# Causal masking in the attention stage moved from PE mask matmuls to a VectorE masked row maximum and a Pool select on the exponentials

A Trainium2 kernel in raw Bass, reviewed for correctness before it was run.

## The reference

~~~python
import numpy as np
import jax
import jax.numpy as jnp
def _softmax(x, axis=-1):
    return jax.nn.softmax(x, axis=axis)
def _gelu(x):
    return jax.nn.gelu(x, approximate=True)
def _silu(x):
    return jax.nn.silu(x)
def _sigmoid(x):
    return jax.nn.sigmoid(x)
def _layernorm(x, axis=-1, eps=1e-05):
    m = jnp.mean(x, axis=axis, keepdims=True)
    v = jnp.var(x, axis=axis, keepdims=True)
    return (x - m) / jnp.sqrt(v + eps)
def _scatter_add(tgt, idx, src, axis=0):
    return tgt.at[idx].add(src)
def _segment_sum(src, seg, n):
    return jax.ops.segment_sum(src, seg, n)
kernel_name = 'mk_seq_postln_d1_jaxref_r4_69a562'
def setup_inputs(seed: int=0):
    np.random.seed(seed)
    _w = jnp.asarray
    def _L0_attn_setup():
        import jax, jax.numpy as jnp
        import numpy as np
        B, L, D = (2, 512, 256)
        H, HD = (16, 64)
        LD = 64
        key = jax.random.key(seed)
        ks = jax.random.split(key, 6)
        s = lambda fan_in: 1.0 / np.sqrt(fan_in)
        x_bld = jax.random.normal(ks[0], (B, L, D), dtype=jnp.float32)
        Wq = jax.random.normal(ks[1], (D, H, HD), dtype=jnp.float32) * s(D)
        Wkv_down = jax.random.normal(ks[2], (D, LD), dtype=jnp.float32) * s(D)
        Wk_up = jax.random.normal(ks[3], (LD, H, HD), dtype=jnp.float32) * s(LD)
        Wv_up = jax.random.normal(ks[4], (LD, H, HD), dtype=jnp.float32) * s(LD)
        Wout = jax.random.normal(ks[5], (H, HD, D), dtype=jnp.float32) * s(H * HD)
        return {'x_bld': x_bld, 'Wq': Wq, 'Wkv_down': Wkv_down, 'Wk_up': Wk_up, 'Wv_up': Wv_up, 'Wout': Wout}
    _L0_attn_in = _L0_attn_setup()
    def _L0_ffn_setup():
        import math
        import jax, jax.numpy as jnp
        import numpy as np
        CAPACITY_FACTOR = 1.25
        key = jax.random.key(seed)
        ks = jax.random.split(key, 5)
        B, S, H, F, E = (4, 1024, 256, 256, 32)
        scale_in = 1.0 / math.sqrt(H)
        scale_mid = 1.0 / math.sqrt(F)
        return {'x': jax.random.normal(ks[0], (B, S, H), dtype=jnp.float32), 'w_router': jax.random.normal(ks[1], (H, E), dtype=jnp.float32) * scale_in, 'w_gate': jax.random.normal(ks[2], (E, H, F), dtype=jnp.float32) * scale_in, 'w_up': jax.random.normal(ks[3], (E, H, F), dtype=jnp.float32) * scale_in, 'w_down': jax.random.normal(ks[4], (E, F, H), dtype=jnp.float32) * scale_mid}
    _L0_ffn_in = _L0_ffn_setup()
    _d = {'L0_attn_x_bld': _L0_attn_in['x_bld'], 'L0_attn_Wq': _L0_attn_in['Wq'], 'L0_attn_Wkv_down': _L0_attn_in['Wkv_down'], 'L0_attn_Wk_up': _L0_attn_in['Wk_up'], 'L0_attn_Wv_up': _L0_attn_in['Wv_up'], 'L0_attn_Wout': _L0_attn_in['Wout'], 'L0_ffn_w_router': _L0_ffn_in['w_router'], 'L0_ffn_w_gate': _L0_ffn_in['w_gate'], 'L0_ffn_w_up': _L0_ffn_in['w_up'], 'L0_ffn_w_down': _L0_ffn_in['w_down']}
    _x0 = _d['L0_attn_x_bld']
    _d['L0_attn_x_bld'] = jax.random.normal(jax.random.fold_in(jax.random.key(seed), 1), (8, 1024, 256), dtype=_x0.dtype)
    del _x0
    return _d
def reference(L0_attn_x_bld, L0_attn_Wq, L0_attn_Wkv_down, L0_attn_Wk_up, L0_attn_Wv_up, L0_attn_Wout, L0_ffn_w_router, L0_ffn_w_gate, L0_ffn_w_up, L0_ffn_w_down):
    def _L0_attn_ref(x_bld, Wq, Wkv_down, Wk_up, Wv_up, Wout):
        import jax, jax.numpy as jnp
        import numpy as np
        B, L, D = (2, 512, 256)
        H, HD = (16, 64)
        LD = 64
        q_blhd = jnp.einsum('bld,dhk->blhk', x_bld, Wq)
        latent_bll = jnp.einsum('bld,dc->blc', x_bld, Wkv_down)
        k_blhd = jnp.einsum('blc,chk->blhk', latent_bll, Wk_up)
        v_blhd = jnp.einsum('blc,chk->blhk', latent_bll, Wv_up)
        attn = jnp.einsum('bqhd,bkhd->bhqk', q_blhd, k_blhd) / jnp.sqrt(jnp.asarray(HD, dtype=x_bld.dtype))
        l = x_bld.shape[1]
        mask = (jnp.arange(l)[None, :] <= jnp.arange(l)[:, None])[None, None]
        neg_inf = jnp.finfo(attn.dtype).min
        attn = jax.nn.softmax(jnp.where(mask, attn, neg_inf), axis=-1)
        y_blhd = jnp.einsum('bhqk,bkhd->bqhd', attn, v_blhd)
        return jnp.einsum('bqhd,hdo->bqo', y_blhd, Wout)
    def _L0_ffn_ref(x, w_router, w_gate, w_up, w_down):
        import math
        import jax, jax.numpy as jnp
        import numpy as np
        CAPACITY_FACTOR = 1.25
        B, S, H = x.shape
        E = w_gate.shape[0]
        T = B * S
        C = int(math.ceil(CAPACITY_FACTOR * T / E))
        xt = x.reshape(T, H)
        logits = xt @ w_router
        probs = jax.nn.softmax(logits, axis=-1)
        top1 = jnp.argmax(probs, axis=-1)
        gate = jnp.take_along_axis(probs, top1[:, None], axis=1)[:, 0]
        onehot = jax.nn.one_hot(top1, E, dtype=jnp.int32)
        pos = jnp.cumsum(onehot, axis=0)[jnp.arange(T), top1] - 1
        accepted = pos < C
        slot = jnp.where(accepted, top1 * C + pos, E * C)
        buf = jnp.zeros((E * C + 1, H), dtype=x.dtype).at[slot].set(xt)
        buf = buf[:E * C].reshape(E, C, H)
        g = jnp.einsum('ech,ehf->ecf', buf, w_gate)
        u = jnp.einsum('ech,ehf->ecf', buf, w_up)
        y = jnp.einsum('ecf,efh->ech', jax.nn.silu(g) * u, w_down)
        out_tok = y.reshape(E * C, H)[jnp.clip(slot, 0, E * C - 1)]
        out_tok = jnp.where(accepted[:, None], out_tok * gate[:, None], 0.0)
        return (xt + out_tok).reshape(B, S, H)
    x = L0_attn_x_bld
    x = _layernorm(x + _L0_attn_ref(x, L0_attn_Wq, L0_attn_Wkv_down, L0_attn_Wk_up, L0_attn_Wv_up, L0_attn_Wout), axis=-1)
    x = _layernorm(x + _L0_ffn_ref(x, L0_ffn_w_router, L0_ffn_w_gate, L0_ffn_w_up, L0_ffn_w_down), axis=-1)
    return x
_drawn_inputs = setup_inputs
def setup_inputs(seed=0):
    import zlib
    import numpy as np
    out = dict(_drawn_inputs(seed))
    spreads = {}
    factors = {}
    for name, (base, spread) in spreads.items():
        noise = np.random.default_rng([zlib.crc32(name.encode()), seed]).standard_normal(out[name].shape)
        drawn = base * np.exp(spread * noise) if base else spread * noise
        out[name] = jnp.asarray(drawn.astype(out[name].dtype))
    for name, factor in factors.items():
        out[name] = (out[name] * factor).astype(out[name].dtype)
    return out
~~~

## The kernel before

This version passed the check below.

Parts that the change does not touch are left out, as marked.

~~~python
import math
from contextlib import ExitStack
import numpy as np
import concourse.bass as bass
from concourse import mybir
ALU = mybir.AluOpType
ACT = mybir.ActivationFunctionType
AX = mybir.AxisListType
F32 = mybir.dt.float32
F32R = mybir.dt.float32r
BF16 = mybir.dt.bfloat16
I32 = mybir.dt.int32
P = 128
BANK = 512
EPS = 1e-5
MASKED = -1e30
FAR = 2.0 ** 22
def build_layer(nc, x, Wq, Wkv, Wk_up, Wv_up, Wout, w_router, w_gate, w_up, w_down, out):
    B, L, D = x.shape
    _, H, HD = Wq.shape
    LD = Wkv.shape[1]
    E, _, F = w_gate.shape
    T = B * L
    C = int(math.ceil(1.25 * T / E))
    NT = L // P
    NPAIR = H // 2
    KD = D // P
    KF = F // P
    HPB = BANK // P
    assert HD == 64 and LD == 64 and KD == 2 and KF == 2 and NT == 8 and D == 256 and C <= BANK
    SLOTS = E * C
    W = D + 2
    GATE, TOKEN = D, D + 1
    BLOCKS = [(r, min(P, C - r)) for r in range(0, C, P)]
    NB = len(BLOCKS)
    AHEAD = 8
    assert E % AHEAD == 0
    PAIRS = B * NPAIR
    NSLOT = 12
    SLOT = [(0, j) for j in range(HPB)] + [(1, j) for j in range(NT)]
    first_query = lambda t: P * max(0, SLOT[t][1] - HPB * SLOT[t][0])
    on_diagonal = lambda t: SLOT[t][1] >= HPB * SLOT[t][0]
    UNITS = ([(h, i, 0) for i in range(HPB) for h in range(2)]
             + [(h, i, k) for i in range(HPB, NT) for h in range(2) for k in range(2)])
    NU = len(UNITS)
    UNITS_AT = [range(2 * t, 2 * t + 2) for t in range(NSLOT)]
    assert NU == 2 * NSLOT
    NPROBS = 6
    NHEADS = NPAIR + 1
    NADD = 11
    ADDS_OF = [2, 2, 3, 4, 5, 5, 6, 7, 8, 9, 10, 11]
    slots_x = nc.dram_tensor("slots_x", [SLOTS, W], F32, kind="Internal").ap()
    x_tiles = x.rearrange("b (t p) d -> b p t d", p=P)
    out_tiles = out.rearrange("b (t p) d -> b p t d", p=P)
    out_rows = out.rearrange("b l d -> (b l) d")
    with ExitStack() as ctx:
        def sb(name, shape, dt=F32, stack=ctx):
            return stack.enter_context(nc.sbuf_tensor(name, shape, dt))
        def sem(name):
            return ctx.enter_context(nc.semaphore(name))
        turned_ps = [ctx.enter_context(nc.psum_tensor(f"turned_ps{i}", [P, 2, BANK], F32)) for i in range(2)]
        row_ps = [ctx.enter_context(nc.psum_tensor(f"row_ps{i}", [P, BANK], F32)) for i in range(2)]
        value_ps = ctx.enter_context(nc.psum_tensor("value_ps", [P, BANK], F32))
        misc_ps = ctx.enter_context(nc.psum_tensor("misc_ps", [P, BANK], F32))
        ident = sb("ident", [P, P])
        stat6 = sb("stat6", [P, 16, 6])
        mean_var = sb("mean_var", [P, 16, 2])
        var_eps = sb("var_eps", [P, 16])
        rstd = sb("rstd", [P, 16])
        minus_half = sb("minus_half", [P, 16])
        attn = ExitStack()
        ident_bf = sb("ident_bf", [P, P], BF16, attn)
        future_bf = sb("future_bf", [P, P], BF16, attn)
        past_bf = sb("past_bf", [P, P], BF16, attn)
        before_bf = sb("before_bf", [P, P], BF16, attn)
        ones_bf = sb("ones_bf", [P, P], BF16, attn)
        ones_f = sb("ones_f", [P, LD], F32, attn)
        expert_m = sb("expert_m", [P, E], F32, attn)
        expert_i = sb("expert_i", [P, E], I32, attn)
        x_in = [sb(f"x_in{i}", [P, NT, D], F32, attn) for i in range(2)]
        xT_hi = sb("xT_hi", [P, KD, L], F32R, attn)
        xT_lo = sb("xT_lo", [P, KD, L], F32R, attn)
        lat_hi = [sb(f"lat_hi{i}", [P, L], F32R, attn) for i in range(2)]
        lat_lo = [sb(f"lat_lo{i}", [LD + 1, L], F32R, attn) for i in range(2)]
        lat_keys = [sb(f"lat_keys{i}", [P, NT, LD], F32, attn) for i in range(2)]
        fold_hi = sb("fold_hi", [P, KD, NPAIR * P], F32R, attn)
        fold_lo = sb("fold_lo", [P, KD, NPAIR * P], F32R, attn)
        fold_v = sb("fold_v", [P, NPAIR, D], F32, attn)
        q_hl = [sb(f"q_hl{i}", [P, 2, L], F32R, attn) for i in range(2)]
        q_max = sb("q_max", [LD + 1, 2, 2, BANK], F32R, attn)
        probs = sb("probs", [P, NPROBS, 2, BANK], F32, attn)
# ... lines 92 to 129 left out
        ZR = 2
# ... lines 131 to 141 left out
        tail.close()
        const_ready = sem("const_ready")
        w_loaded = sem("w_loaded")
        zeroed = sem("zeroed")
# ... lines 146 to 150 left out
        wkv_split = sem("wkv_split")
        fold_hi_done = sem("fold_hi_done")
        xT_hi_done = sem("xT_hi_done")
        lat_hi_done = sem("lat_hi_done")
        lat_full_done = sem("lat_full_done")
        q_hi_done = sem("q_hi_done")
        rows_full = sem("rows_full")
        max_done = sem("max_done")
        max_combined = sem("max_combined")
        q_max_loaded = [sem(f"q_max_loaded{c}") for c in range(2)]
        turned_full = sem("turned_full")
        exp_done = sem("exp_done")
        values_done = sem("values_done")
        value_free = sem("value_free")
        added = sem("added")
        sums_turned = sem("sums_turned")
        inverse_done = sem("inverse_done")
        inverse_rows = sem("inverse_rows")
        normalised = sem("normalised")
        dve_step = sem("dve_step")
        var_ready = sem("var_ready")
        rstd_ready = sem("rstd_ready")
        x1_ready = sem("x1_ready")
        alone_step = sem("alone_step")
        alone_scale = sem("alone_scale")
        alone_ready = sem("alone_ready")
        alone_stored = sem("alone_stored")
        logit_ready = sem("logit_ready")
        gate_exp = sem("gate_exp")
        onehot_ready = sem("onehot_ready")
        routed = sem("routed")
# ... lines 182 to 194 left out
        FIRST_USES = ([("wqT", c) for c in range(4)] + [("wkT", 0), ("wvT", 0)]
# ... lines 196 to 199 left out
        FIRST = {u: i for i, u in enumerate(FIRST_USES)}
        first_bank = lambda n: turned_ps[n // 2 % 2][:, n % 2, :]
        EARLY, LATE = {}, {}
        for gp in range(PAIRS):
            b, p = divmod(gp, NPAIR)
            late = {t: [] for t in range(NSLOT)}
            late[0].append(("maxT", gp, 1))
            if gp + 1 < PAIRS:
# ... lines 208 to 212 left out
            if gp + 2 < PAIRS:
                late[9 if p == NPAIR - 2 else 8].append(("q", gp + 2, 0))
            if b and p == 0:
                for i in range(NT):
# ... lines 217 to 232 left out
        LAST = B - 1
        ENDING = ([("sums", PAIRS - 1, 1)] + [("proj", LAST, i) for i in range(NT)]
                  + [("x1T", LAST, hf, kd) for hf in range(2) for kd in range(KD)] + [("logits", LAST), ("pos", LAST)])
        MISC_USES = [("maxT", 0, 0)]
# ... lines 237 to 240 left out
        MISC = {u: i for i, u in enumerate(MISC_USES)}
# ... lines 242 to 258 left out
        NCONST = 18
        block = ctx.enter_context(nc.Block())
        @block.sync
        def _(sp):
# ... lines 263 to 269 left out
            for b in range(2):
                sp.dma_start(x_in[b][:, :, :], x_tiles[b]).then_inc(x_loaded[b], 16)
            sp.wait_ge(const_ready, 2)
            zero_view = slots_x.rearrange("(n r p) w -> n p r w", r=ZR, p=P)
            for n in range(zero_view.shape[0]):
                sp.dma_start(zero_view[n], zero_rows).then_inc(zeroed, 16)
            def load_q_max(gp, c):
                cols = slice(c * BANK, (c + 1) * BANK)
                sp.wait_ge(q_hi_done, 2 * gp + c + 1)
                for h in range(2):
                    sp.dma_start(q_max[0:LD, c, h, :].bitcast(F32), q_hl[gp % 2][h * LD:(h + 1) * LD, h, cols].bitcast(F32)
                                 ).then_inc(q_max_loaded[c], 16)
                wait_emptied(sp, ("maxT", gp, c))
# ... lines 283 to 285 left out
            for gp in range(PAIRS):
                b, p = divmod(gp, NPAIR)
                if gp:
                    sp.wait_ge(turned_full, NSLOT * gp)
                load_q_max(gp, 1)
                if gp + 1 < PAIRS:
                    sp.wait_ge(turned_full, NSLOT * gp + HPB)
                    load_q_max(gp + 1, 0)
                if b and p == 2:
# ... lines 295 to 311 left out
                    sp.dma_start(ex_x[0:nr, k, n, :], slots_x[e * C + r0:e * C + r0 + nr, :]).then_inc(ex_loaded[k], 16)
            for e in range(E):
                if e >= AHEAD:
                    sp.wait_ge(ex_sent[e % 4], 16 * NB * ((e - AHEAD) // 4 + 1))
                load_expert(e)
            for k in range(4):
                sp.wait_ge(ex_sent[k], 16 * NB * (E // 4))
        @block.gpsimd
        def _(pool):
            nc.gpsimd.memset(zero_rows[:, :, 0:TOKEN], 0.0).then_inc(const_ready, 1)
            nc.gpsimd.memset(zero_rows[:, :, TOKEN:W].bitcast(I32), int(FAR)).then_inc(const_ready, 1)
            nc.gpsimd.memset(mean_var[:, :, :], 0.0).then_inc(const_ready, 1)
            nc.gpsimd.iota(token_i[:, :], [[P, NT]], base=0, channel_multiplier=1).then_inc(const_ready, 1)
            nc.gpsimd.memset(earlier[:, :, :], 0.0).then_inc(const_ready, 1)
            nc.gpsimd.memset(ident[:, :], 0.0).then_inc(const_ready, 1)
            nc.gpsimd.memset(future_bf[:, :], 0.0).then_inc(const_ready, 1)
            nc.gpsimd.memset(past_bf[:, :], 0.0).then_inc(const_ready, 1)
            nc.gpsimd.memset(before_bf[:, :], 1.0).then_inc(const_ready, 1)
            nc.gpsimd.memset(ones_bf[:, :], 1.0).then_inc(const_ready, 1)
            nc.gpsimd.memset(minus_half[:, :], -0.5).then_inc(const_ready, 1)
            nc.gpsimd.iota(expert_i[:, :], [[1, E]], base=-E, channel_multiplier=0).then_inc(const_ready, 1)
            pool.wait_ge(const_ready, 12)
            nc.gpsimd.affine_select(out=ident[:, :], in_=ident[:, :], pattern=[[-1, P]], compare_op=ALU.not_equal,
                                    fill=1.0, base=0, channel_multiplier=1).then_inc(const_ready, 1)
            nc.gpsimd.affine_select(out=future_bf[:, :], in_=future_bf[:, :], pattern=[[-1, P]], compare_op=ALU.is_ge,
                                    fill=MASKED, base=0, channel_multiplier=1).then_inc(const_ready, 1)
            nc.gpsimd.affine_select(out=past_bf[:, :], in_=past_bf[:, :], pattern=[[1, P]], compare_op=ALU.is_ge,
                                    fill=MASKED, base=0, channel_multiplier=-1).then_inc(const_ready, 1)
            nc.gpsimd.affine_select(out=before_bf[:, :], in_=before_bf[:, :], pattern=[[1, P]], compare_op=ALU.is_gt,
                                    fill=0.0, base=0, channel_multiplier=-1).then_inc(const_ready, 1)
            nc.gpsimd.tensor_copy(expert_m[:, :], expert_i[:, :]).then_inc(const_ready, 1)
            nc.gpsimd.tensor_copy(token_f[:, :], token_i[:, :]).then_inc(const_ready, 1)
            nc.gpsimd.memset(ones_f[:, :], 1.0)
            pool.wait_ge(const_ready, NCONST)
            nc.gpsimd.tensor_copy(ident_bf[:, :], ident[:, :]).then_inc(const_ready, 1)
            pool.wait_ge(w_loaded, 16 * 7)
            nc.gpsimd.tensor_copy(wkv_hi[:, :, :], wkv2[:, :, :]).then_inc(wkv_split, 1)
            pool.wait_ge(wkv_split, 1)
            nc.gpsimd.tensor_tensor(wkv_lo[:, :, :], wkv2[:, :, :], wkv_hi[:, :, :].bitcast(F32), ALU.subtract
                                    ).then_inc(wkv_split, 1)
            pool.wait_ge(zeroed, 16 * (SLOTS // (ZR * P)))
            def add_probs(gp, t):
                c, j = SLOT[t]
                n = gp * NSLOT + t
                now = probs[:, n % NPROBS]
                q0 = first_query(t)
                pool.wait_ge(exp_done, n + 1)
                if c == 0 and j == 0:
                    if gp:
                        pool.wait_ge(misc_full, MISC["sums", gp - 1, 0] + 1)
                    nc.gpsimd.tensor_copy(sums[0][:, :, 0:P], now[:, :, 0:P]).then_inc(added, 1)
                elif j == 1:
                    if c == 1 and gp:
                        pool.wait_ge(misc_full, MISC["sums", gp - 1, 1] + 1)
                    before = probs[:, (n - 1) % NPROBS]
                    nc.gpsimd.tensor_tensor(sums[c][:, :, q0:BANK], before[:, :, q0:BANK], now[:, :, q0:BANK], ALU.add
                                            ).then_inc(added, 1)
                elif j > 1:
                    pool.wait_ge(added, gp * NADD + ADDS_OF[t] - 1)
                    nc.gpsimd.tensor_tensor(sums[c][:, :, q0:BANK], sums[c][:, :, q0:BANK], now[:, :, q0:BANK], ALU.add
                                            ).then_inc(added, 1)
            def divide(gp, c):
                dst = headsT[:, gp % NHEADS, c * BANK:(c + 1) * BANK]
                pool.wait_ge(value_free, 2 * gp + c + 1)
                pool.wait_ge(inverse_rows, 2 * gp + c + 1)
                nc.gpsimd.tensor_tensor(dst, dst, rinv_rows[c][:, :], ALU.mult).then_inc(normalised, 1)
            def roots(b, hf):
                tiles = slice(hf * HPB, (hf + 1) * HPB)
                pool.wait_ge(var_ready, b * 2 + hf + 1)
                nc.gpsimd.tensor_tensor(rstd[:, tiles], var_eps[:, tiles], minus_half[:, tiles], ALU.pow
                                        ).then_inc(rstd_ready, 1)
                pool.wait_ge(rstd_ready, b * 2 + hf + 1)
                nc.gpsimd.tensor_tensor(alone[:, 0, tiles], rstd[:, tiles], rstd[:, tiles], ALU.mult
                                        ).then_inc(alone_step, 1)
                pool.wait_ge(alone_step, b * 6 + hf * 3 + 1)
                nc.gpsimd.tensor_tensor(alone[:, 0, tiles], alone[:, 0, tiles], mean_var[:, tiles, 1], ALU.mult
                                        ).then_inc(alone_step, 1)
                pool.wait_ge(alone_step, b * 6 + hf * 3 + 2)
                nc.gpsimd.tensor_scalar(alone[:, 1, tiles], alone[:, 0, tiles], EPS / 4, None, ALU.add
                                        ).then_inc(alone_step, 1)
                pool.wait_ge(alone_step, b * 6 + hf * 3 + 3)
                nc.gpsimd.tensor_tensor(alone[:, 2, tiles], alone[:, 1, tiles], minus_half[:, tiles], ALU.pow
                                        ).then_inc(alone_scale, 1)
            def send(b, i):
                pool.wait_ge(send_ready, b + 1)
                nc.gpsimd.indirect_dma_start(
                    out=slots_x, out_offset=bass.IndirectOffsetOnAxis(ap=send_idx[:, i:i + 1], axis=0),
                    in_=x1[:, i, :], in_offset=None, bounds_check=SLOTS - 1, oob_is_err=False).then_inc(sent, 16)
            for gp in range(PAIRS):
                b, p = divmod(gp, NPAIR)
                for t in range(NSLOT):
                    add_probs(gp, t)
                    if gp and t == 4:
# ... lines 405 to 414 left out
            for i in range(NT):
                send(LAST, i)
            pool.wait_ge(sent, 16 * NT * B)
            pool.wait_ge(alone_stored, 16 * B)
            def root(e):
                part = slice(e % 4 * NB, (e % 4 + 1) * NB)
                pool.wait_ge(var_ready, 2 * B + e + 1)
                nc.gpsimd.tensor_tensor(rstd[:, part], var_eps[:, part], minus_half[:, part], ALU.pow
                                        ).then_inc(rstd_ready, 1)
                pool.wait_ge(rstd_ready, 2 * B + e + 1)
                nc.gpsimd.tensor_tensor(shift[:, part], neg_mean[:, part], rstd[:, part], ALU.mult
                                        ).then_inc(shift_ready, 1)
            def send_back(e):
                pool.wait_ge(ex_o_ready, e + 1)
                for n, (r0, nr) in enumerate(BLOCKS):
                    nc.gpsimd.indirect_dma_start(
# ... lines 431 to 442 left out
        def _(pe):
# ... lines 444 to 452 left out
            def full_of(use):
                return first_full if use in FIRST else misc_full
            pe.wait_ge(const_ready, NCONST + 1)
            pe.wait_ge(w_loaded, 16 * 7)
            for c in range(4):
# ... lines 458 to 480 left out
            for h in range(2):
                rows = slice(h * HD, (h + 1) * HD)
                for c in range(4):
                    bank = take(("V", h, c))
                    for j in (2 * c, 2 * c + 1):
                        mm = nc.tensor.matmul(bank[rows, (j % 2) * D:(j % 2 + 1) * D], wvT[rows, j * LD:(j + 1) * LD],
                                              wout_in[rows, j, :], start=True, stop=True)
                    mm.then_inc(first_full, 1)
            def product(bank, w_hi, w_lo, hf):
                passes = [(w, x, kd) for w, x in ((w_hi, xT_hi), (w_lo, xT_hi), (w_hi, xT_lo)) for kd in range(KD)]
                for n, (w, x, kd) in enumerate(passes):
                    mm = nc.tensor.matmul(bank, w[:, kd, :], x[:, kd, hf * BANK:(hf + 1) * BANK],
                                          start=(n == 0), stop=(n == len(passes) - 1))
                return mm
            def turn_x(b, c):
# ... lines 496 to 499 left out
                for k in range(HPB):
                    mm = nc.tensor.transpose(bank[:, k * P:(k + 1) * P], x_in[b % 2][:, t0 + k, kd * P:(kd + 1) * P],
                                             ident[:, :])
                mm.then_inc(full_of(use), 1)
# ... lines 504 to 509 left out
            def turn_latents(b):
# ... lines 511 to 513 left out
                for j in range(NT):
                    mm = nc.tensor.transpose(bank[:, j * LD:(j + 1) * LD], lat_full[:, j * P:(j + 1) * P], ident[0:LD, 0:LD])
                mm.then_inc(full_of(use), 1)
            def project_q(gp, hf):
# ... lines 518 to 522 left out
                bank = take(use)
                w = slice(p * P, (p + 1) * P)
                product(bank, fold_hi[:, :, w], fold_lo[:, :, w], hf).then_inc(full_of(use), 1)
            def row_scores(gp, u):
                h, i, k = UNITS[u]
                n = gp * NU + u
                b = gp // NPAIR
                if u in (0, 2 * HPB):
                    wait_emptied(pe, ("q", gp, u // (2 * HPB)))
                    if gp % NPAIR == 0:
                        wait_emptied(pe, ("lat", b, u // (2 * HPB)))
                if n >= 2:
                    pe.wait_ge(max_done, n - 1)
                k0, k1 = k * BANK, min((i + 1) * P, (k + 1) * BANK)
                dst = row_ps[n % 2]
                last = k1 == (i + 1) * P
                mm = nc.tensor.matmul(dst[:, 0:k1 - k0], q_hl[gp % 2][:, h, i * P:(i + 1) * P], lat_hi[b % 2][:, k0:k1],
                                      start=True, stop=not last)
                if last:
                    mm = nc.tensor.matmul(dst[:, k1 - k0 - P:k1 - k0], ident_bf[:, :], future_bf[:, :], start=False, stop=True)
                mm.then_inc(rows_full, 1)
            def turn_max(gp, c):
                use = ("maxT", gp, c)
                bank = take(use)
                if c == 0:
                    pe.wait_ge(max_done, gp * NU + 2 * HPB)
                else:
                    pe.wait_ge(max_combined, gp + 1)
                nc.tensor.transpose(bank[0:NT, 0:P], neg_max[c][:, :], ident[:, :]).then_inc(misc_full, 1)
            def turned_scores(gp, t):
                n = gp * NSLOT + t
                c, j = SLOT[t]
                b = gp // NPAIR
                if n >= 2:
                    pe.wait_ge(exp_done, n - 1)
                q0 = first_query(t)
                keys = slice(j * P, (j + 1) * P)
                cols = slice(c * BANK + q0, (c + 1) * BANK)
                for h in range(2):
                    dst = turned_ps[n % 2][:, h, q0:BANK]
                    nc.tensor.matmul(dst, lat_hi[b % 2][:, keys], q_hl[gp % 2][:, h, cols], start=True, stop=False)
                    if on_diagonal(t):
                        nc.tensor.matmul(turned_ps[n % 2][:, h, q0:q0 + P], ident_bf[:, :], past_bf[:, :],
                                         start=False, stop=False)
                    if h == 0 and j == 0:
                        pe.wait_ge(q_max_loaded[c], 48 * (gp + 1))
                    mm = nc.tensor.matmul(dst, lat_lo[b % 2][:, keys], q_max[:, c, h, q0:BANK], start=False, stop=True)
                mm.then_inc(turned_full, 1)
            def values(n0):
                for n in (n0, n0 + 1):
                    gp, t = divmod(n, NSLOT)
                    c, j = SLOT[t]
                    b = gp // NPAIR
                    if j == 0:
                        if 2 * gp + c:
                            pe.wait_ge(value_free, 2 * gp + c)
                        if gp % NPAIR == 0 and c == 0:
                            wait_emptied(pe, ("keys", b))
                    if n == n0:
                        pe.wait_ge(exp_done, n0 + 2)
                    q0 = first_query(t)
                    for h in range(2):
                        mm = nc.tensor.matmul(value_ps[h * LD:(h + 1) * LD, q0:BANK], lat_keys[b % 2][:, j, :],
                                              probs[:, n % NPROBS, h, q0:BANK], start=(j == 0),
                                              stop=(j == HPB * (c + 1) - 1))
                mm.then_inc(values_done, 1)
            def total(gp, c):
                bank = take(("sums", gp, c))
                pe.wait_ge(added, gp * NADD + (HPB if c == 0 else NADD))
                for h in range(2):
                    mm = nc.tensor.matmul(bank[h * LD:(h + 1) * LD, :], ones_f[:, :], sums[c][:, h, :], start=True, stop=True)
                mm.then_inc(misc_full, 1)
            def project_out(b, i):
                bank = take(("proj", b, i))
                if i % HPB == 0:
                    pe.wait_ge(normalised, 2 * (NPAIR * (b + 1) - 1) + i // HPB + 1)
                for j in range(NPAIR):
                    mm = nc.tensor.matmul(bank[:, 0:D], headsT[:, (NPAIR * b + j) % NHEADS, i * P:(i + 1) * P], fold_v[:, j, :],
                                          start=(j == 0), stop=(j == NPAIR - 1))
                mm.then_inc(misc_full, 1)
            def turn_x1(b, hf, kd):
                bank = take(("x1T", b, hf, kd))
                pe.wait_ge(x1_ready, b * 2 + hf + 1)
                for k in range(HPB):
                    mm = nc.tensor.transpose(bank[:, k * P:(k + 1) * P], x1[:, hf * HPB + k, kd * P:(kd + 1) * P], ident[:, :])
                mm.then_inc(misc_full, 1)
            def route(b):
                bank = take(("logits", b))
                for i in range(NT):
                    for kd in range(KD):
                        mm = nc.tensor.matmul(bank[:, i * E:(i + 1) * E], x1T[:, kd, i * P:(i + 1) * P],
                                              wr[:, kd, :], start=(kd == 0), stop=(kd == KD - 1))
                mm.then_inc(misc_full, 1)
            def count(b):
                bank = take(("pos", b))
                pe.wait_ge(onehot_ready, b + 1)
                nc.tensor.matmul(bank[:, 0:NT * E], before_bf[:, :], onehot[:, :, :].rearrange("p t e -> p (t e)"),
                                 start=True, stop=False)
                for d in range(1, NT):
                    nc.tensor.matmul(bank[:, d * E:NT * E], ones_bf[:, :],
                                     onehot[:, 0:NT - d, :].rearrange("p t e -> p (t e)"), start=False, stop=False)
                nc.tensor.matmul(bank[:, 0:NT * E], ones_bf[:, :], earlier[:, :, :].rearrange("p t e -> p (t e)"),
                                 start=False, stop=True).then_inc(misc_full, 1)
            STAGES = {"xT": turn_x, "lat": make_latents, "keys": turn_latents, "q": project_q, "maxT": turn_max,
                      "sums": total, "proj": project_out, "x1T": turn_x1, "logits": route, "pos": count}
# ... lines 628 to 702 left out
        def _(act):
            for name, dst in (("wkT", wkT), ("wvT", wvT)):
                use = (name, 0)
                bank = wait_full(act, use)
                nc.scalar.copy(dst, bank).then_inc(free_of(use), 1)
            for h in range(2):
                for kd in range(KD):
# ... lines 710 to 723 left out
            def high_latents(b, hf):
                cols = slice(hf * BANK, (hf + 1) * BANK)
                bank = wait_full(act, ("lat", b, hf))
                nc.scalar.copy(lat_hi[b % 2][:, cols], bank).then_inc(lat_hi_done, 1)
                nc.scalar.copy(lat_full[:, cols], bank[0:LD, :]).then_inc(lat_full_done, 1)
            def high_q(gp, hf):
                cols = slice(hf * BANK, (hf + 1) * BANK)
                bank = wait_full(act, ("q", gp, hf))
                nc.scalar.copy(q_hl[gp % 2][0:LD, 0, cols], bank[0:LD, :])
                nc.scalar.copy(q_hl[gp % 2][LD:, 1, cols], bank[LD:, :]).then_inc(q_hi_done, 1)
            def copy_x1T(b, hf, kd):
                use = ("x1T", b, hf, kd)
                bank = wait_full(act, use)
                nc.scalar.copy(x1T[:, kd, hf * BANK:(hf + 1) * BANK], bank).then_inc(free_of(use), 1)
            STAGES = {"xT": high_x, "lat": high_latents, "q": high_q, "x1T": copy_x1T}
            def exponentials(gp, t):
# ... lines 740 to 742 left out
                if n >= NPROBS:
                    before = n - NPROBS
                    act.wait_ge(values_done, before // 2 + 1)
                    act.wait_ge(added, before // NSLOT * NADD + ADDS_OF[before % NSLOT])
                nc.scalar.activation(probs[:, n % NPROBS, :, q0:BANK], turned_ps[n % 2][:, :, q0:BANK], ACT.Exp
                                     ).then_inc(exp_done, 1)
            def copy_heads(gp, c):
                if gp >= NHEADS and gp % NPAIR == 1 and c == 0:
                    act.wait_ge(misc_full, MISC["proj", gp // NPAIR - 1, NT - 1] + 1)
                last = gp * NSLOT + (HPB - 1 if c == 0 else NSLOT - 1)
                act.wait_ge(values_done, last // 2 + 1)
                nc.scalar.copy(headsT[:, gp % NHEADS, c * BANK:(c + 1) * BANK], value_ps[:, :]).then_inc(value_free, 1)
            def pass_alone(b, i):
# ... lines 756 to 758 left out
                if i == NT - 1:
                    ins.then_inc(alone_ready, 1)
            def gate_exponentials(b):
                act.wait_ge(logit_ready, b + 1)
# ... lines 763 to 793 left out
            def activate(e):
                for f in range(KF):
                    act.wait_ge(ex_g_full, e * KF + f + 1)
                    nc.scalar.activation(ex_s[:, e % 4, f, :], turned_ps[f][:, 0, 0:C], ACT.Silu).then_inc(ex_s_ready, 1)
            def normalise_out(e):
                act.wait_ge(shift_ready, e + 1)
                for n, (r0, nr) in enumerate(BLOCKS):
                    k = e % 4 * NB + n
                    last = nc.scalar.activation(ex_y[0:nr, e % 4, n, :], ex_y[0:nr, e % 4, n, :], ACT.Identity,
                                                bias=shift[0:nr, k:k + 1], scale=rstd[0:nr, k:k + 1])
                last.then_inc(ex_o_ready, 1)
            for e in range(0, E, 2):
                for u in range(2):
# ... lines 807 to 813 left out
        def _(dve):
            steps = [0]
            def step(ins):
                steps[0] += 1
                ins.then_inc(dve_step, 1)
            def settle():
                dve.wait_ge(dve_step, steps[0])
# ... lines 821 to 826 left out
            for h in range(2):
                for kd in range(KD):
                    use = ("A", h, kd)
                    part = lambda w: w[:, kd, :].rearrange("p (j h c) -> p j h c", h=2, c=LD)[:, :, h, :]
                    dve.wait_ge(fold_hi_done, h * KD + kd + 1)
                    bank = wait_full(dve, use)
# ... lines 833 to 842 left out
            def low_latents(b, hf):
# ... lines 844 to 847 left out
                cols = slice(hf * BANK, (hf + 1) * BANK)
                nc.vector.tensor_tensor(lat_lo[b % 2][0:LD, cols], bank[0:LD, :], lat_hi[b % 2][0:LD, cols].bitcast(F32),
                                        ALU.subtract).then_inc(free_of(use), 1)
            def copy_keys(b):
# ... lines 852 to 854 left out
            def low_q(gp, hf):
# ... lines 856 to 858 left out
                cols = slice(hf * BANK, (hf + 1) * BANK)
                q = q_hl[gp % 2]
                nc.vector.tensor_tensor(q[LD:, 0, cols], bank[0:LD, :], q[0:LD, 0, cols].bitcast(F32), ALU.subtract)
                nc.vector.tensor_tensor(q[0:LD, 1, cols], bank[LD:, :], q[LD:, 1, cols].bitcast(F32), ALU.subtract
                                        ).then_inc(free_of(use), 1)
            def row_max(gp, u):
                h, i, k = UNITS[u]
                n = gp * NU + u
                c = i // HPB
                width = min((i + 1) * P, (k + 1) * BANK) - k * BANK
                at = h * HPB + i % HPB
                if u in (0, 2 * HPB) and gp:
                    dve.wait_ge(misc_full, MISC["maxT", gp - 1, c] + 1)
                dst = neg_max[0][:, at:at + 1] if c == 0 else unit_max[:, at, k:k + 1]
                dve.wait_ge(rows_full, n + 1)
                ins = nc.vector.tensor_reduce(dst, row_ps[n % 2][:, 0:width], AX.X, ALU.max, negate=True)
                ins.then_inc(max_done, 1)
                if u == NU - 1:
                    dve.wait_ge(max_done, n + 1)
                    nc.vector.tensor_reduce(neg_max[1][:, :], unit_max[:, :, :], AX.X, ALU.min).then_inc(max_combined, 1)
            def copy_max(gp, c):
                use = ("maxT", gp, c)
                if gp:
                    dve.wait_ge(q_max_loaded[c], 48 * gp)
                bank = wait_full(dve, use)
                nc.vector.tensor_copy(max_rows[c][:, :], bank[0:NT, 0:P]).then_inc(misc_free, 1)
            def invert(gp, c):
                use = ("sums", gp, c)
                n = 2 * gp + c
                bank = wait_full(dve, use)
                nc.vector.transpose(sums_cols[:, :], bank).then_inc(misc_free, 1)
                wait_emptied(dve, use)
# ... lines 891 to 900 left out
            def add_x(b, i):
# ... lines 902 to 905 left out
                bank = wait_full(dve, use)
                nc.vector.tensor_tensor(x1[:, i, 0:D], bank[:, 0:D], x_in[b % 2][:, i, :], ALU.add).then_inc(misc_free, 1)
                if i % HPB:
                    statistics(b, i - 1)
                if i % HPB == HPB - 1:
                    statistics(b, i)
            def variance(b, hf):
                tiles = slice(hf * HPB, (hf + 1) * HPB)
                settle()
                for i in range(hf * HPB, (hf + 1) * HPB):
                    last = nc.vector.bn_aggr(mean_var[:, i, :], stat6[:, i, :])
                step(last)
                settle()
                nc.vector.tensor_scalar(var_eps[:, tiles], mean_var[:, tiles, 1], EPS, None, ALU.add).then_inc(var_ready, 1)
            def normalise(b, hf):
                dve.wait_ge(rstd_ready, b * 2 + hf + 1)
                for i in range(hf * HPB, (hf + 1) * HPB):
                    last = nc.vector.tensor_scalar(x1[:, i, 0:D], x1[:, i, 0:D], mean_var[:, i, 0:1], rstd[:, i:i + 1],
                                                   ALU.subtract, ALU.mult)
                last.then_inc(x1_ready, 1)
            over = lambda k: rt[:, k, :].unsqueeze(2).to_broadcast([P, NT, E])
            each = expert_m[:, :].unsqueeze(1).to_broadcast([P, NT, E])
# ... lines 928 to 942 left out
            def place(b):
# ... lines 944 to 965 left out
                settle()
                nc.vector.tensor_scalar(token_f[:, :], token_f[:, :], float(L), None, ALU.add).then_inc(routed, 1)
                nc.vector.tensor_copy(send_idx[:, :], rt[:, 8, :]).then_inc(send_ready, 1)
            STAGES = {"xT": low_x, "lat": low_latents, "keys": copy_keys, "q": low_q, "maxT": copy_max, "sums": invert,
# ... lines 970 to 1011 left out
            def add_to_rows(e):
# ... lines 1013 to 1015 left out
                for n, (r0, nr) in enumerate(BLOCKS):
# ... lines 1017 to 1019 left out
                    last = nc.vector.scalar_tensor_tensor(ex_y[0:nr, e % 4, n, :], ex_ring[2 + bank][0:nr, 0:D],
                                                          row[:, GATE:TOKEN], row[:, 0:D], ALU.mult, ALU.add)
                    last.then_inc(ex_y_free[bank], 1)
                for n, (r0, nr) in enumerate(BLOCKS):
                    bank, uses = y_use(e, n)
# ... lines 1025 to 1044 left out
_INS = ["L0_attn_x_bld", "L0_attn_Wq", "L0_attn_Wkv_down", "L0_attn_Wk_up", "L0_attn_Wv_up", "L0_attn_Wout",
        "L0_ffn_w_router", "L0_ffn_w_gate", "L0_ffn_w_up", "L0_ffn_w_down"]
_OUT = "layer_out"
def kernel(**inputs):
# ... lines 1049 to 1052 left out
    for name in _INS:
        a = np.ascontiguousarray(inputs[name])
        arrays["in_" + name] = a
        aps.append(nc.dram_tensor("in_" + name, a.shape, mybir.dt.from_np(a.dtype), kind="ExternalInput").ap())
    aps.append(nc.dram_tensor(_OUT, inputs["L0_attn_x_bld"].shape, F32, kind="ExternalOutput").ap())
# ... lines 1058 to 1061 left out
~~~

## The change

The change takes the bf16 mask matmuls off the tensor engine. The row maximum adds an fp32 triangle `future` while VectorE reduces the scores, using `tensor_tensor_reduce` with a negated minimum. The transposed scores are exponentiated unmasked, and Pool then zeroes the future half of each diagonal block in place with `affine_select`. A new semaphore, `kept`, makes the value matmuls wait for the zeroed block, and the row units are reordered so both heads of one key half are adjacent.

~~~diff
--- before.py
+++ after.py
@@ -40,12 +40,13 @@
     SLOT = [(0, j) for j in range(HPB)] + [(1, j) for j in range(NT)]
     first_query = lambda t: P * max(0, SLOT[t][1] - HPB * SLOT[t][0])
     on_diagonal = lambda t: SLOT[t][1] >= HPB * SLOT[t][0]
     UNITS = ([(h, i, 0) for i in range(HPB) for h in range(2)]
-             + [(h, i, k) for i in range(HPB, NT) for h in range(2) for k in range(2)])
+             + [(h, i, k) for i in range(HPB, NT) for k in range(2) for h in range(2)])
     NU = len(UNITS)
     UNITS_AT = [range(2 * t, 2 * t + 2) for t in range(NSLOT)]
     assert NU == 2 * NSLOT
+    kept_by = lambda n: n // NSLOT * NT + sum(on_diagonal(t) for t in range(n % NSLOT + 1))
     NPROBS = 6
     NHEADS = NPAIR + 1
     NADD = 11
     ADDS_OF = [2, 2, 3, 4, 5, 5, 6, 7, 8, 9, 10, 11]
@@ -69,10 +70,10 @@
         rstd = sb("rstd", [P, 16])
         minus_half = sb("minus_half", [P, 16])
         attn = ExitStack()
         ident_bf = sb("ident_bf", [P, P], BF16, attn)
-        future_bf = sb("future_bf", [P, P], BF16, attn)
-        past_bf = sb("past_bf", [P, P], BF16, attn)
+        future = sb("future", [P, BANK], F32, attn)
+        masked_row = sb("masked_row", [P, BANK], F32, attn)
         before_bf = sb("before_bf", [P, P], BF16, attn)
         ones_bf = sb("ones_bf", [P, P], BF16, attn)
         ones_f = sb("ones_f", [P, LD], F32, attn)
         expert_m = sb("expert_m", [P, E], F32, attn)
@@ -162,9 +163,9 @@
         exp_done = sem("exp_done")
         values_done = sem("values_done")
         value_free = sem("value_free")
         added = sem("added")
-        sums_turned = sem("sums_turned")
+        kept = sem("kept")
         inverse_done = sem("inverse_done")
         inverse_rows = sem("inverse_rows")
         normalised = sem("normalised")
         dve_step = sem("dve_step")
@@ -323,26 +324,25 @@
             nc.gpsimd.memset(mean_var[:, :, :], 0.0).then_inc(const_ready, 1)
             nc.gpsimd.iota(token_i[:, :], [[P, NT]], base=0, channel_multiplier=1).then_inc(const_ready, 1)
             nc.gpsimd.memset(earlier[:, :, :], 0.0).then_inc(const_ready, 1)
             nc.gpsimd.memset(ident[:, :], 0.0).then_inc(const_ready, 1)
-            nc.gpsimd.memset(future_bf[:, :], 0.0).then_inc(const_ready, 1)
-            nc.gpsimd.memset(past_bf[:, :], 0.0).then_inc(const_ready, 1)
+            nc.gpsimd.memset(future[:, :], 0.0).then_inc(const_ready, 1)
+            nc.gpsimd.memset(ones_f[:, :], 1.0).then_inc(const_ready, 1)
             nc.gpsimd.memset(before_bf[:, :], 1.0).then_inc(const_ready, 1)
             nc.gpsimd.memset(ones_bf[:, :], 1.0).then_inc(const_ready, 1)
             nc.gpsimd.memset(minus_half[:, :], -0.5).then_inc(const_ready, 1)
             nc.gpsimd.iota(expert_i[:, :], [[1, E]], base=-E, channel_multiplier=0).then_inc(const_ready, 1)
             pool.wait_ge(const_ready, 12)
             nc.gpsimd.affine_select(out=ident[:, :], in_=ident[:, :], pattern=[[-1, P]], compare_op=ALU.not_equal,
                                     fill=1.0, base=0, channel_multiplier=1).then_inc(const_ready, 1)
-            nc.gpsimd.affine_select(out=future_bf[:, :], in_=future_bf[:, :], pattern=[[-1, P]], compare_op=ALU.is_ge,
-                                    fill=MASKED, base=0, channel_multiplier=1).then_inc(const_ready, 1)
-            nc.gpsimd.affine_select(out=past_bf[:, :], in_=past_bf[:, :], pattern=[[1, P]], compare_op=ALU.is_ge,
-                                    fill=MASKED, base=0, channel_multiplier=-1).then_inc(const_ready, 1)
+            nc.gpsimd.affine_select(out=future[:, BANK - P:], in_=future[:, BANK - P:], pattern=[[-1, P]],
+                                    compare_op=ALU.is_ge, fill=MASKED, base=0, channel_multiplier=1
+                                    ).then_inc(const_ready, 1)
             nc.gpsimd.affine_select(out=before_bf[:, :], in_=before_bf[:, :], pattern=[[1, P]], compare_op=ALU.is_gt,
                                     fill=0.0, base=0, channel_multiplier=-1).then_inc(const_ready, 1)
             nc.gpsimd.tensor_copy(expert_m[:, :], expert_i[:, :]).then_inc(const_ready, 1)
             nc.gpsimd.tensor_copy(token_f[:, :], token_i[:, :]).then_inc(const_ready, 1)
-            nc.gpsimd.memset(ones_f[:, :], 1.0)
+            pool.sem_inc(const_ready, 1)
             pool.wait_ge(const_ready, NCONST)
             nc.gpsimd.tensor_copy(ident_bf[:, :], ident[:, :]).then_inc(const_ready, 1)
             pool.wait_ge(w_loaded, 16 * 7)
             nc.gpsimd.tensor_copy(wkv_hi[:, :, :], wkv2[:, :, :]).then_inc(wkv_split, 1)
@@ -355,8 +355,13 @@
                 n = gp * NSLOT + t
                 now = probs[:, n % NPROBS]
                 q0 = first_query(t)
                 pool.wait_ge(exp_done, n + 1)
+                if on_diagonal(t):
+                    nc.gpsimd.affine_select(out=now[:, :, q0:q0 + P], in_=now[:, :, q0:q0 + P], pattern=[[0, 2], [1, P]],
+                                            compare_op=ALU.is_ge, fill=0.0, base=0, channel_multiplier=-1
+                                            ).then_inc(kept, 1)
+                    pool.wait_ge(kept, kept_by(n))
                 if c == 0 and j == 0:
                     if gp:
                         pool.wait_ge(misc_full, MISC["sums", gp - 1, 0] + 1)
                     nc.gpsimd.tensor_copy(sums[0][:, :, 0:P], now[:, :, 0:P]).then_inc(added, 1)
@@ -534,14 +539,10 @@
                 if n >= 2:
                     pe.wait_ge(max_done, n - 1)
                 k0, k1 = k * BANK, min((i + 1) * P, (k + 1) * BANK)
                 dst = row_ps[n % 2]
-                last = k1 == (i + 1) * P
-                mm = nc.tensor.matmul(dst[:, 0:k1 - k0], q_hl[gp % 2][:, h, i * P:(i + 1) * P], lat_hi[b % 2][:, k0:k1],
-                                      start=True, stop=not last)
-                if last:
-                    mm = nc.tensor.matmul(dst[:, k1 - k0 - P:k1 - k0], ident_bf[:, :], future_bf[:, :], start=False, stop=True)
-                mm.then_inc(rows_full, 1)
+                nc.tensor.matmul(dst[:, 0:k1 - k0], q_hl[gp % 2][:, h, i * P:(i + 1) * P], lat_hi[b % 2][:, k0:k1],
+                                 start=True, stop=True).then_inc(rows_full, 1)
             def turn_max(gp, c):
                 use = ("maxT", gp, c)
                 bank = take(use)
                 if c == 0:
@@ -560,11 +561,8 @@
                 cols = slice(c * BANK + q0, (c + 1) * BANK)
                 for h in range(2):
                     dst = turned_ps[n % 2][:, h, q0:BANK]
                     nc.tensor.matmul(dst, lat_hi[b % 2][:, keys], q_hl[gp % 2][:, h, cols], start=True, stop=False)
-                    if on_diagonal(t):
-                        nc.tensor.matmul(turned_ps[n % 2][:, h, q0:q0 + P], ident_bf[:, :], past_bf[:, :],
-                                         start=False, stop=False)
                     if h == 0 and j == 0:
                         pe.wait_ge(q_max_loaded[c], 48 * (gp + 1))
                     mm = nc.tensor.matmul(dst, lat_lo[b % 2][:, keys], q_max[:, c, h, q0:BANK], start=False, stop=True)
                 mm.then_inc(turned_full, 1)
@@ -579,8 +577,10 @@
                         if gp % NPAIR == 0 and c == 0:
                             wait_emptied(pe, ("keys", b))
                     if n == n0:
                         pe.wait_ge(exp_done, n0 + 2)
+                    if on_diagonal(t):
+                        pe.wait_ge(kept, kept_by(n))
                     q0 = first_query(t)
                     for h in range(2):
                         mm = nc.tensor.matmul(value_ps[h * LD:(h + 1) * LD, q0:BANK], lat_keys[b % 2][:, j, :],
                                               probs[:, n % NPROBS, h, q0:BANK], start=(j == 0),
@@ -870,10 +870,15 @@
                 if u in (0, 2 * HPB) and gp:
                     dve.wait_ge(misc_full, MISC["maxT", gp - 1, c] + 1)
                 dst = neg_max[0][:, at:at + 1] if c == 0 else unit_max[:, at, k:k + 1]
                 dve.wait_ge(rows_full, n + 1)
-                ins = nc.vector.tensor_reduce(dst, row_ps[n % 2][:, 0:width], AX.X, ALU.max, negate=True)
-                ins.then_inc(max_done, 1)
+                if k * BANK + width == (i + 1) * P:
+                    nc.vector.tensor_tensor_reduce(masked_row[:, 0:width], row_ps[n % 2][:, 0:width], future[:, BANK - width:],
+                                                   scale=-1.0, scalar=-MASKED, op0=ALU.add, op1=ALU.min, accum_out=dst
+                                                   ).then_inc(max_done, 1)
+                else:
+                    nc.vector.tensor_reduce(dst, row_ps[n % 2][:, 0:width], AX.X, ALU.max, negate=True
+                                            ).then_inc(max_done, 1)
                 if u == NU - 1:
                     dve.wait_ge(max_done, n + 1)
                     nc.vector.tensor_reduce(neg_max[1][:, :], unit_max[:, :, :], AX.X, ALU.min).then_inc(max_combined, 1)
             def copy_max(gp, c):
~~~

## The check

The check is the build for the chip, then a run in the instruction-level simulator with its race detector on. The run must end, and the outputs must be finite and agree with the reference within bounds. The ways it can end:

A. it passes
B. a data race: two accesses to the same memory (SBUF, PSUM or DRAM) that nothing orders, a PSUM bank conflict among them
C. a semaphore race: a wait that different increments can meet, or an increment or clear that is not ordered with a wait and can change what the wait sees
D. deadlock or hang: instructions wait on each other for ever, whether the build finds the cycle, the simulator stops, or the run times out
E. NaN or inf turns up in an output or on the way
F. wrong values: finite, but they differ from the reference by more than the check allows
G. a read of memory that was never written or still holds another tile's data, or an access out of bounds
H. the build refuses the kernel: no space, an operand or instruction that the hardware rules do not allow, or a check of the builder such as low-precision accumulation
I. the chip stops the program with an error

## The review, before the run

**`probs`, which now has a second writer.**
- ACT writes a slot and increments `exp_done`. Pool waits `exp_done >= n + 1`, rewrites `now[:, :, q0:q0 + P]`, increments `kept` and waits for it before its own sums read the slot.
- PE reads after `pe.wait_ge(kept, kept_by(n))`, issued for each diagonal `n` of the pair.
- ACT reuses the slot after `values_done` and `added` of `n - 6`. Pool's add follows its `kept` wait, so the select is covered. For t = 0, `ADDS_OF[0] = 2` also covers the add at t = 1.

**Counts of `kept`.** The diagonal slots are t = 0..3 and t = 8..11, which is eight per pair and equals `NT`. `kept_by(n)` gives 1..4, stays at 4 over t = 4..7, then 5..8. The last value is 512. It matches the increments on every trip.

**Mask geometry.**
- On diagonal slots `q0 = P*(j - 4c)`, so the block is the square one. Partition is key and free index is query; `-p + f >= 0` keeps past and present. The zero step in `[[0, 2], [1, P]]` repeats it for both heads.
- `future` keeps `p - f >= 0` in its last 128 columns, and `future[:, BANK - width:]` aligns that triangle with the last 128 keys.
- The test `k * BANK + width == (i + 1) * P` holds for all i < 4, and for k = 1 when i >= 4.

**Numerics.** Future scores now pass through Exp, less a maximum that excludes them. Scores have a deviation near 1, so the excess is perhaps 12 to 15, far below the fp32 limit near 88. The select replaces rather than multiplies, so zeros are exact. `scale=-1.0` with `min` starting from `1e30` yields minus the masked maximum, provided `scalar` is the seed of the reduction.

**Constants.** Twelve increments precede `wait_ge(const_ready, 12)`. Three selects, two copies and `pool.sem_inc` bring 18. The sequencer's increment may come before the engine's, but a wait for 18 needs all of them, and no visible wait lies between 13 and 17. PE waits for 19, and `rows_full` carries that order to VectorE's first read of `future`. `ones_f` is now counted as well.

**PSUM.** `row_ps` keeps its `max_done`/`rows_full` handshake, and both reduce forms increment `max_done`. The Trainium skill's "PSUM — Partial Sum Buffer" page allows a VectorE instruction one PSUM tensor input; this one has `row_ps` in PSUM and `future` in SBUF. With the mask matmuls gone, start and stop flags still bracket each group.

**Reordered units.** `at` and `k` still address distinct columns. The first eight units are still c = 0, and `max_combined` follows the last unit.

**Deadlock.** Pool blocks between slots on `divide`, `roots` and `send`, and PE now follows Pool more closely than the six-slot ring made it. At t = 4 a stalled Pool holds back PE through `kept` only from the values of t = 8, since t = 4..7 need no `kept`. At t = 0, `kept` fires before the `sums` wait. The remaining call sites are not shown, so some risk stays.

**Space.** `future` and `masked_row` take 4 KiB per partition in place of 512 B. Adding up the visible and inferred attention buffers gives a little over 200 KiB. The Trainium skill's SBUF page gives about 208 KiB usable, so this is close and cannot be settled here.

**Least trust: `masked_row`.** It is scratch that every diagonal unit writes and nothing reads. Unit n is ordered after unit n-2 through `max_done` and `rows_full`, but not after unit n-1. That leaves a write after write on one engine. VectorE's queue is FIFO and the kernel already relies on in-order completion on an engine: the two `high_q` copies share one increment. A read after write would need a semaphore, but there is none here. A strict detector might still object.

Chances: A 57%, B 14%, C 3%, D 6%, E 1%, F 4%, G 1%, H 13%, I 1%.

Forecast: A

## The result

The version failed with a data race.

~~~text
RaceCondition: Single-core race (core 0)
WRITE(masked_row) without proper synchronization with prior op WRITE(masked_row) which is DVE instruction #24, but this WRITE is only synchronized with DVE instructions through #18.
Prior Instruction I-24036 : DVE TENSOR_TENSOR_REDUCE_ADD_MIN wait:S[rows_full]>=1 out=[dt.float32@masked_row_set:[[512, 128], [1, 128]], dt.float32@neg_max0_set:[[8, 128], [1, 1]]] in=[dt.float32@row_ps0_set:[[512, 128], [1, 128]], dt.float32@future_set+384:[[512, 128], [1, 128]], 1000000000000000000000000000000, -1] isa_opcode=174 verify=True op_name=TENSOR_TENSOR_REDUCE_ADD_MIN rd1_en=True subdim=0 shape=CustomDveShape.TTSS imm2=0.0 row=1 perf_max=0 stateful=False 
Current Instruction I-24038 : DVE TENSOR_TENSOR_REDUCE_ADD_MIN wait:S[rows_full]>=2 out=[dt.float32@masked_row_set:[[512, 128], [1, 128]], dt.float32@neg_max0_set+4:[[8, 128], [1, 1]]] in=[dt.float32@row_ps1_set:[[512, 128], [1, 128]], dt.float32@future_set+384:[[512, 128], [1, 128]], 1000000000000000000000000000000, -1] isa_opcode=174 verify=True op_name=TENSOR_TENSOR_REDUCE_ADD_MIN rd1_en=True subdim=0 shape=CustomDveShape.TTSS imm2=0.0 row=1 perf_max=0 stateful=False 
~~~

## The repair

A later version passed the same check. Against the failing version:

~~~diff
--- before.py
+++ after.py
@@ -66,19 +66,19 @@
         ident = sb("ident", [P, P])
         stat6 = sb("stat6", [P, 16, 6])
         mean_var = sb("mean_var", [P, 16, 2])
         var_eps = sb("var_eps", [P, 16])
         rstd = sb("rstd", [P, 16])
         minus_half = sb("minus_half", [P, 16])
         attn = ExitStack()
         ident_bf = sb("ident_bf", [P, P], BF16, attn)
         future = sb("future", [P, BANK], F32, attn)
-        masked_row = sb("masked_row", [P, BANK], F32, attn)
+        masked_row = [sb(f"masked_row{i}", [P, BANK], BF16, attn) for i in range(2)]
         before_bf = sb("before_bf", [P, P], BF16, attn)
         ones_bf = sb("ones_bf", [P, P], BF16, attn)
         ones_f = sb("ones_f", [P, LD], F32, attn)
         expert_m = sb("expert_m", [P, E], F32, attn)
         expert_i = sb("expert_i", [P, E], I32, attn)
         x_in = [sb(f"x_in{i}", [P, NT, D], F32, attn) for i in range(2)]
         xT_hi = sb("xT_hi", [P, KD, L], F32R, attn)
         xT_lo = sb("xT_lo", [P, KD, L], F32R, attn)
         lat_hi = [sb(f"lat_hi{i}", [P, L], F32R, attn) for i in range(2)]
@@ -866,19 +866,19 @@
                 n = gp * NU + u
                 c = i // HPB
                 width = min((i + 1) * P, (k + 1) * BANK) - k * BANK
                 at = h * HPB + i % HPB
                 if u in (0, 2 * HPB) and gp:
                     dve.wait_ge(misc_full, MISC["maxT", gp - 1, c] + 1)
                 dst = neg_max[0][:, at:at + 1] if c == 0 else unit_max[:, at, k:k + 1]
                 dve.wait_ge(rows_full, n + 1)
                 if k * BANK + width == (i + 1) * P:
-                    nc.vector.tensor_tensor_reduce(masked_row[:, 0:width], row_ps[n % 2][:, 0:width], future[:, BANK - width:],
+                    nc.vector.tensor_tensor_reduce(masked_row[n % 2][:, 0:width], row_ps[n % 2][:, 0:width], future[:, BANK - width:],
                                                    scale=-1.0, scalar=-MASKED, op0=ALU.add, op1=ALU.min, accum_out=dst
                                                    ).then_inc(max_done, 1)
                 else:
                     nc.vector.tensor_reduce(dst, row_ps[n % 2][:, 0:width], AX.X, ALU.max, negate=True
                                             ).then_inc(max_done, 1)
                 if u == NU - 1:
                     dve.wait_ge(max_done, n + 1)
                     nc.vector.tensor_reduce(neg_max[1][:, :], unit_max[:, :, :], AX.X, ALU.min).then_inc(max_combined, 1)
             def copy_max(gp, c):
~~~

## Which parts matter

Each of these was run through the same check:

- only the part of the repair at lines 875 to 875 (from `nc.vector.tensor_tensor_reduce(masked_row[:, 0:width], row_ps[n % 2][:`) of the failing version: was refused by the build ("IndexError: too many indices for AP: access pattern is 1-dimensional, but 2 were indexed /   line 1063, in kernel: build_layer(nc, *aps) /   line 813, in build_layer: @block.vector")

## Why

The fault is that `masked_row` is one scratch buffer, `masked_row = sb("masked_row", [P, BANK], F32, attn)`. Every diagonal row unit writes it from column 0 on: `nc.vector.tensor_tensor_reduce(masked_row[:, 0:width], ...)`. Within a head pair, `row_max` places no wait on VectorE for the unit just before; its wait at `u == NU - 1` comes after the pair's last unit.

The first two units of head pair 0 already collide. `UNITS` begins `(0, 0, 0)`, `(1, 0, 0)`. For both, `width` is 128, and `k * BANK + width == (i + 1) * P` reads 128 == 128, so both take the new branch. `at` is 0 for the first and 4 for the second. The tool's two instructions agree: outputs `neg_max0_set` and `neg_max0_set+4`, inputs `row_ps0_set` and `row_ps1_set`, waits `rows_full` >= 1 and >= 2.

Within a pair, the order between units that `row_max` and `row_scores` give goes through PE. Unit n on VectorE waits `rows_full >= n + 1`. PE raises that count after `pe.wait_ge(max_done, n - 1)`, a wait it makes only `if n >= 2`. So by this path unit n is known to follow units 0 to n-2, but not unit n-1. For n = 1 there is no `max_done` wait at all. The second write is therefore tied only to older VectorE work, which is the report's "only synchronized with DVE instructions through #18", while the first write is #24.

That distance of two suits the unit's other operands. `row_ps[n % 2]` alternates, and each unit's `dst` is its own column. The old `tensor_reduce` had no full-width output. The new instruction's elementwise output brought in a depth-one buffer under a depth-two handshake.

The reordering of `UNITS` does not cause the reported pair, since the first eight units are unchanged. For i >= 4 it does put the two diagonal units (k = 1, h = 0 and 1) next to each other. In the old order they stood two apart, which the handshake would have ordered.

The repair declares two buffers and writes `masked_row[n % 2]`. The previous writer of the same buffer is then at the nearest unit n-2, whose completion `max_done` and `rows_full` already carry. `n` is `gp * NU + u`, so the parity runs on across pairs. This is a real ordering for each buffer, not a silencing of the check.

Both hunks are needed. With the indexed line alone the build stopped with an `IndexError`, because `masked_row[n % 2]` on a single tensor is a one-dimensional access pattern. The change to BF16 does not act on the race. It keeps the scratch at 2 KiB per partition (2 x 512 x 2 bytes, against 512 x 4). Whether two F32 buffers would fit was not run.

A wait `dve.wait_ge(max_done, n)` before the instruction should also order the writes, at the cost of serialising the units (not run).

The repaired version passed with `kept`, the selects, the constants and the unit order untouched, so those parts did not fail this check.

## On a chip

Probably only the checker objects. The diff brings in `masked_row` and shows its one use, a write, so no instruction reads the bytes whose order is in doubt, and each unit's real result goes to its own column through `accum_out`. This rests on the code; no chip run is shown.

## The review in hindsight

The review named the cause and chose another letter. It wrote that unit n is ordered after unit n-2 "but not after unit n-1", which is the tool's finding, and then set it aside with "VectorE's queue is FIFO and the kernel already relies on in-order completion on an engine: the two `high_q` copies share one increment." It did add that "A strict detector might still object."

That precedent does not cover the case. The two `high_q` copies write disjoint regions, `[0:LD, 0, cols]` and `[LD:, 1, cols]`, so the earlier pass with them does not show how the detector treats two VectorE writes to the same bytes.

The kernel holds evidence the other way. VectorE waits on its own `dve_step` through `settle()`. It also waits `dve.wait_ge(max_done, n + 1)` before reading `unit_max`. Pool waits on `added` between its own updates of `sums`. Those whose operands are printed guard reads after writes, but they show same-engine order being supplied by semaphores rather than by the queue.

The check was stated to run with a race detector, so whether the value is read mattered less than whether an increment and a wait lie between the writes. Giving B 14% after writing out the missing edge was the wrong weight. The work on `kept`, the mask geometry and the constants was consistent with the later passing run.

## What to carry to other kernels

When an instruction is replaced by one with an extra full-width output, treat that scratch as a buffer like any other: count its depth against the distance the existing handshake guarantees. On VectorE, a handshake that orders n after n-2 but not after n-1 leaves a single buffer written by both n and n-1 unordered: look for a second copy, a further wait or an explicit drain, and check any readers as well. Under this race detector, program order on VectorE did not order these two writes to the same bytes, even though nothing read them.
